# A change to a kernel

A Trainium2 kernel in Tile for eight cores. Each change is traced through the code before it is run; then its result is given, and at the end why.

## The inputs

From the reference program:

~~~python
kernel_name = 'mk_xattn_ffn_d1_seqx_r4_575066'
~~~

The reference program's inputs, by name, type and shape, before any split over the cores:

~~~text
x: bfloat16 [4, 1024, 256]
ctx_768: bfloat16 [4, 64, 192]
L0_xattn_Wq: bfloat16 [256, 256]
L0_xattn_bq: bfloat16 [256]
L0_xattn_Wk: bfloat16 [192, 256]
L0_xattn_bk: bfloat16 [256]
L0_xattn_Wv: bfloat16 [192, 256]
L0_xattn_bv: bfloat16 [256]
L0_xattn_Wo: bfloat16 [256, 256]
L0_xattn_bo: bfloat16 [256]
L0_ffn_gate_w: bfloat16 [8, 256]
L0_ffn_sh_gate: bfloat16 [512, 256]
L0_ffn_sh_up: bfloat16 [512, 256]
L0_ffn_sh_down: bfloat16 [256, 512]
L0_ffn_eg: bfloat16 [8, 512, 256]
L0_ffn_eu: bfloat16 [8, 512, 256]
L0_ffn_ed: bfloat16 [8, 256, 512]
~~~

## The kernel

This version passes the check below.

~~~python
import numpy as np
import ml_dtypes
import concourse.bass as bass
from concourse import mybir
from concourse.kernels.custom_comms.mesh import tile_mesh_allgather_device
BF = mybir.dt.bfloat16
F32 = mybir.dt.float32
ALU = mybir.AluOpType
ACT = mybir.ActivationFunctionType
AX = mybir.AxisListType
GROUPS = [list(range(8))]
EPS = 1e-5
CLAMP = 10000.0
def input_shard_spec():
    ab = ("core_a", "core_b")
    all3 = ("core_a", "core_b", "hbm")
    return {
        "x": (ab, "hbm", None),
        "ctx_768": (ab, None, None),
        "L0_ffn_eg": (all3, None, None),
        "L0_ffn_eu": (all3, None, None),
        "L0_ffn_ed": (all3, None, None),
    }
def _consts():
    c = np.zeros((128, 128 + 8 + 2 + 1024), np.float32)
    c[:, :128] = np.eye(128)
    p = np.arange(128)
    c[:, 128:136] = (p[:, None] // 16 == np.arange(8)[None, :])
    c[:, 136:138] = (p[:, None] // 64 == np.arange(2)[None, :])
    neg = np.zeros((16, 8, 128), np.float32)
    for hp in range(8):
        for q in range(128):
            neg[2 * hp + q // 64, hp, q] = -1.0
    c[:16, 138:] = neg.reshape(16, 1024)
    return c.astype(ml_dtypes.bfloat16)
def kernel(tc, ins, outs):
    nc = tc.nc
    out = outs[0]
    V, S, G, T, SY = nc.vector, nc.scalar, nc.gpsimd, nc.tensor, nc.sync
    x = ins["x"][0]
    ctx = ins["ctx_768"][0]
    with tc.sbuf_pool(name="w", bufs=1) as wp, tc.sbuf_pool(name="work", bufs=2) as kp, \
            tc.psum_pool(name="ps", bufs=1) as pp:
        def ps(name, bufs=6):
            return pp.tile([128, 512], F32, tag="mm", bufs=bufs, name=name)
        def pst(name):
            return pp.tile([128, 1024], BF, tag="tr", bufs=2, name=name)
        con = wp.tile([128, 1162], BF, name="con")
        ctab = nc.inline_tensor(_consts(), name="ctab")
        x_sb = wp.tile([128, 4, 256], BF, name="x_sb")
        SY.dma_start(out=x_sb[:], in_=x.rearrange("(p j) d -> p j d", j=4))
        S.dma_start(out=con[:], in_=ctab[:, :])
        ident = con[:, 0:128]
        mask8 = con[:, 128:136]
        mask2 = con[:, 136:138]
        negind = con[0:16, 138:1162].rearrange("p (h q) -> p h q", h=8)
        ctx2 = wp.tile([128, 192], BF, name="ctx2")
        S.dma_start(out=ctx2[0:64, :], in_=ctx)
        S.dma_start(out=ctx2[64:128, :], in_=ctx)
        weg = wp.tile([128, 4, 256], BF, name="weg")
        weu = wp.tile([128, 4, 256], BF, name="weu")
        wed = wp.tile([128, 2, 512], BF, name="wed")
        SY.dma_start(out=weg[:], in_=ins["L0_ffn_eg"][0].rearrange("(a p) d -> p a d", p=128))
        SY.dma_start(out=weu[:], in_=ins["L0_ffn_eu"][0].rearrange("(a p) d -> p a d", p=128))
        SY.dma_start(out=wed[:], in_=ins["L0_ffn_ed"][0].rearrange("(b p) h -> p b h", p=128))
        wq = wp.tile([128, 2, 256], BF, name="wq")
        S.dma_start(out=wq[:], in_=ins["L0_xattn_Wq"].rearrange("(b p) d -> p b d", p=128))
        wk = wp.tile([128, 2, 256], BF, name="wk")
        wv = wp.tile([128, 2, 256], BF, name="wv")
        for t, n in ((wk, "L0_xattn_Wk"), (wv, "L0_xattn_Wv")):
            S.dma_start(out=t[:, 0, :], in_=ins[n][0:128, :])
            S.dma_start(out=t[0:64, 1, :], in_=ins[n][128:192, :])
        wo = wp.tile([128, 2, 256], BF, name="wo")
        S.dma_start(out=wo[:], in_=ins["L0_xattn_Wo"].rearrange("(b p) d -> p b d", p=128))
        bqk = wp.tile([128, 4], BF, name="bqk")
        with nc.allow_non_contiguous_dma(reason="bias columns"):
            SY.dma_start(out=bqk[:, 0:2], in_=ins["L0_xattn_bq"].rearrange("(b p) -> p b", p=128))
            SY.dma_start(out=bqk[:, 2:4], in_=ins["L0_xattn_bk"].rearrange("(b p) -> p b", p=128))
        bvo = wp.tile([128, 2, 256], BF, name="bvo")
        SY.dma_start(out=bvo[:, 0, :], in_=ins["L0_xattn_bv"][:].unsqueeze(0).to_broadcast([128, 256]))
        SY.dma_start(out=bvo[:, 1, :], in_=ins["L0_xattn_bo"][:].unsqueeze(0).to_broadcast([128, 256]))
        gw = wp.tile([8, 256], BF, name="gw")
        SY.dma_start(out=gw[:], in_=ins["L0_ffn_gate_w"][:, :])
        sg = wp.tile([128, 4, 256], BF, name="sg")
        su = wp.tile([128, 4, 256], BF, name="su")
        sd = wp.tile([128, 2, 512], BF, name="sd")
        SY.dma_start(out=sg[:], in_=ins["L0_ffn_sh_gate"].rearrange("(a p) d -> p a d", p=128))
        SY.dma_start(out=su[:], in_=ins["L0_ffn_sh_up"].rearrange("(a p) d -> p a d", p=128))
        SY.dma_start(out=sd[:], in_=ins["L0_ffn_sh_down"].rearrange("(b p) h -> p b h", p=128))
        own = wp.tile([128, 3, 1024], BF, name="own")
        shw = wp.tile([128, 3, 1024], BF, name="shw")
        wall = wp.tile([128, 8, 3, 1024], BF, name="wall")
        def wtrans(dst, g_, u_, d_):
            for k, src in ((0, g_), (1, u_)):
                pt = pst("wt")
                for b in range(2):
                    for a in range(4):
                        o = b * 512 + a * 128
                        T.transpose(pt[:, o:o + 128], src[:, a, b * 128:(b + 1) * 128], ident)
                V.tensor_copy(dst[:, k, :], pt[:])
            pt = pst("wt")
            for a in range(4):
                for b in range(2):
                    o = a * 256 + b * 128
                    T.transpose(pt[:, o:o + 128], d_[:, b, a * 128:(a + 1) * 128], ident)
            S.copy(dst[:, 2, :], pt[:])
        wtrans(own, weg, weu, wed)
        tile_mesh_allgather_device(
            tc, wall[:].rearrange("p e k f -> p e (k f)"), own[:].rearrange("p k f -> p (k f)"),
            "R p f -> S p R f", replica_groups=GROUPS)
        epsc = wp.tile([128, 1], F32, name="epsc")
        G.memset(epsc[:], EPS)
        def layernorm_stats(src_tiles, name):
            st = kp.tile([128, 4, 6], F32, name=name + "st")
            mv = kp.tile([128, 4, 2], F32, name=name + "mv")
            rs = kp.tile([128, 4], F32, name=name + "rs")
            for j in range(4):
                V.bn_stats(st[:, j, :], src_tiles[:, j, :])
                V.bn_aggr(mv[:, j, :], st[:, j, :])
            S.activation(rs[:], mv[:, :, 1], ACT.Ln, bias=epsc[:])
            S.activation(rs[:], rs[:], ACT.Exp, scale=-0.5)
            return mv, rs
        mv, rs = layernorm_stats(x_sb, "l1")
        xn = wp.tile([128, 4, 256], BF, name="xn")
        for j in range(4):
            V.tensor_scalar(xn[:, j, :], x_sb[:, j, :], mv[:, j, 0:1], rs[:, j:j + 1],
                            ALU.subtract, ALU.mult)
        def transpose_act(src, name):
            dst = wp.tile([128, 2, 512], BF, name=name)
            pt = pst(name + "p")
            for b in range(2):
                for j in range(4):
                    o = b * 512 + j * 128
                    T.transpose(pt[:, o:o + 128], src[:, j, b * 128:(b + 1) * 128], ident)
            S.copy(dst[:].rearrange("p b t -> p (b t)"), pt[:])
            return dst
        xnT = transpose_act(xn, "xnT")
        ctxT = wp.tile([128, 2, 128], BF, name="ctxT")
        pt = pst("ctxp")
        T.transpose(pt[:, 0:128], ctx2[:, 0:128], ident)
        T.transpose(pt[0:64, 128:256], ctx2[:, 128:192], ident)
        V.tensor_copy(ctxT[:, 0, :], pt[:, 0:128])
        V.tensor_copy(ctxT[0:64, 1, :], pt[0:64, 128:256])
        kps = ps("kps")
        for b in range(2):
            T.matmul(kps[:, b * 64:(b + 1) * 64], wk[:, 0, b * 128:(b + 1) * 128], ctxT[:, 0, 0:64],
                     start=True, stop=False)
            T.matmul(kps[:, b * 64:(b + 1) * 64], wk[0:64, 1, b * 128:(b + 1) * 128], ctxT[0:64, 1, 0:64],
                     start=False, stop=True)
        kT = wp.tile([128, 2, 64], BF, name="kT")
        for b in range(2):
            V.tensor_scalar(kT[:, b, :], kps[:, b * 64:(b + 1) * 64], bqk[:, 2 + b:3 + b], None, ALU.add)
        KB = wp.tile([128, 2, 8, 64], BF, name="KB")
        for b in range(2):
            G.tensor_tensor(KB[:, b], kT[:, b, :].unsqueeze(1).to_broadcast([128, 8, 64]),
                            mask8.unsqueeze(2).to_broadcast([128, 8, 64]), ALU.mult)
        vps = ps("vps")
        T.matmul(vps[:, 0:256], ctxT[:, 0, :], wv[:, 0, :], start=True, stop=False)
        T.matmul(vps[:, 0:256], ctxT[0:64, 1, :], wv[0:64, 1, :], start=False, stop=True)
        v2 = wp.tile([128, 256], BF, name="v2")
        V.tensor_tensor(v2[:], vps[:, 0:256], bvo[:, 0, :], ALU.add)
        VB = wp.tile([128, 8, 2, 17], BF, name="VB")
        for h2 in range(2):
            G.tensor_scalar(VB[:, :, h2, 0:16], v2[:].rearrange("p (h t d) -> p h t d", h=8, t=2)[:, :, h2, :],
                            mask2[:, h2:h2 + 1], None, ALU.mult)
            G.tensor_copy(VB[:, :, h2, 16], mask2[:, h2:h2 + 1].to_broadcast([128, 8]))
        qT = wp.tile([128, 2, 512], BF, name="qT")
        for b in range(2):
            qp = ps("qp")
            for k in range(2):
                T.matmul(qp[:], wq[:, k, b * 128:(b + 1) * 128], xnT[:, k, :], start=(k == 0), stop=(k == 1))
            V.tensor_scalar(qT[:, b, :], qp[:], bqk[:, b:b + 1], 0.25, ALU.add, ALU.mult)
        mx = wp.tile([128, 4, 16], F32, name="mx")
        for j in range(4):
            for b in range(2):
                sp = ps("sp")
                T.matmul(sp[:], qT[:, b, j * 128:(j + 1) * 128], KB[:, b].rearrange("p h k -> p (h k)"),
                         start=True, stop=True)
                V.tensor_reduce(mx[:, j, b * 8:(b + 1) * 8], sp[:].rearrange("p (h k) -> p h k", h=8),
                                AX.X, ALU.max)
        mb = wp.tile([128, 4, 16], BF, name="mb")
        V.tensor_scalar(mb[:], mx[:], CLAMP, -CLAMP, ALU.min, ALU.max)
        mT = wp.tile([16, 512], BF, name="mT")
        pt = pst("mtp")
        for j in range(4):
            T.transpose(pt[0:16, j * 128:(j + 1) * 128], mb[:, j, :], ident)
        V.tensor_copy(mT[:], pt[0:16, 0:512])
        PT = wp.tile([128, 8, 512], BF, name="PT")
        for hp in range(8):
            b, i = hp // 4, hp % 4
            sp = ps("st")
            T.matmul(sp[:], KB[:, b].rearrange("p h k -> p (h k)")[:, i * 128:(i + 1) * 128], qT[:, b, :],
                     start=True, stop=True, skip_group_check=True)
            V.tensor_scalar(sp[:], sp[:], CLAMP, -CLAMP, ALU.min, ALU.max)
            T.matmul(sp[:], negind[:, hp, :], mT[:], start=False, stop=True, skip_group_check=True)
            S.activation(PT[:, hp, :], sp[:], ACT.Exp)
        xb = wp.tile([128, 4, 256], F32, name="xb")
        for j in range(4):
            G.tensor_tensor(xb[:, j, :], x_sb[:, j, :], bvo[:, 1, :], ALU.add)
        x1 = wp.tile([128, 4, 256], F32, name="x1")
        on = wp.tile([128, 4, 256], BF, name="on")
        for j in range(4):
            op = ps("op")
            ov = op[:, 0:272].rearrange("p (h c) -> p h c", c=17)
            for hp in range(8):
                T.matmul(op[:, hp * 34:(hp + 1) * 34], PT[:, hp, j * 128:(j + 1) * 128],
                         VB[:, hp].rearrange("p t d -> p (t d)"), start=True, stop=True)
            rc = kp.tile([128, 16], F32, name="rc")
            V.reciprocal(rc[:], ov[:, :, 16])
            V.tensor_tensor(on[:, j, :].rearrange("p (h d) -> p h d", d=16), ov[:, :, 0:16],
                            rc[:].unsqueeze(2).to_broadcast([128, 16, 16]), ALU.mult)
        oT = transpose_act(on, "oT")
        for j in range(4):
            ap_ = ps("ap_")
            for k in range(2):
                T.matmul(ap_[:, 0:256], oT[:, k, j * 128:(j + 1) * 128], wo[:, k, :], start=(k == 0), stop=(k == 1))
            V.tensor_tensor(x1[:, j, :], ap_[:, 0:256], xb[:, j, :], ALU.add)
        mv, rs = layernorm_stats(x1, "l2")
        x2 = wp.tile([128, 4, 256], F32, name="x2")
        x2h = wp.tile([128, 4, 256], BF, name="x2h")
        x2l = wp.tile([128, 4, 256], BF, name="x2l")
        for j in range(4):
            V.tensor_scalar(x2[:, j, :], x1[:, j, :], mv[:, j, 0:1], rs[:, j:j + 1], ALU.subtract, ALU.mult)
            S.copy(x2h[:, j, :], x2[:, j, :])
            G.tensor_tensor(x2l[:, j, :], x2[:, j, :], x2h[:, j, :], ALU.subtract)
        hT = transpose_act(x2h, "hT")
        lT = transpose_act(x2l, "lT")
        gwT = wp.tile([128, 2, 8], BF, name="gwT")
        pt = pst("gwp")
        for b in range(2):
            T.transpose(pt[:, b * 8:(b + 1) * 8], gw[:, b * 128:(b + 1) * 128], ident[0:8, 0:8])
        V.tensor_copy(gwT[:].rearrange("p b e -> p (b e)"), pt[:, 0:16])
        comb = wp.tile([128, 4, 8], F32, name="comb")
        lp = ps("lp")
        for j in range(4):
            n = 0
            for src in (hT, lT):
                for b in range(2):
                    T.matmul(lp[:, j * 8:(j + 1) * 8], src[:, b, j * 128:(j + 1) * 128], gwT[:, b, :],
                             start=(n == 0), stop=(n == 3))
                    n += 1
        lg = wp.tile([128, 4, 8], F32, name="lg")
        V.tensor_copy(lg[:].rearrange("p j e -> p (j e)"), lp[:, 0:32])
        m8 = wp.tile([128, 4, 8], F32, name="m8")
        for j in range(4):
            V.max(m8[:, j, :], lg[:, j, :])
        dl = wp.tile([128, 4, 8], F32, name="dl")
        V.tensor_tensor(dl[:], lg[:], m8[:, :, 0:1].to_broadcast([128, 4, 8]), ALU.subtract)
        S.activation(dl[:], dl[:], ACT.Exp)
        sel = wp.tile([128, 4, 8], F32, name="sel")
        V.tensor_tensor(sel[:], lg[:], m8[:, :, 1:2].to_broadcast([128, 4, 8]), ALU.is_ge)
        V.tensor_tensor(dl[:], dl[:], sel[:], ALU.mult)
        den = wp.tile([128, 4], F32, name="den")
        V.tensor_reduce(den[:], dl[:], AX.X, ALU.add)
        V.reciprocal(den[:], den[:])
        V.tensor_tensor(comb[:], dl[:], den[:].unsqueeze(2).to_broadcast([128, 4, 8]), ALU.mult)
        acc = x1
        for e in range(9):
            w_ = shw if e == 0 else wall[:, e - 1]
            if e == 0:
                wtrans(shw, sg, su, sd)
            hu = kp.tile([128, 4, 512], BF, name="hu")
            for a in range(4):
                gp = ps("gp")
                up = ps("up")
                for k, dst in ((0, gp), (1, up)):
                    for b in range(2):
                        o = b * 512 + a * 128
                        T.matmul(dst[:], w_[:, k, o:o + 128], hT[:, b, :], start=(b == 0), stop=(b == 1))
                si = kp.tile([128, 512], BF, name="si")
                S.activation(si[:], gp[:], ACT.Silu)
                V.tensor_tensor(hu[:, a, :], up[:], si[:], ALU.mult)
            for j in range(4):
                yp = ps("yp")
                for a in range(4):
                    T.matmul(yp[:, 0:256], hu[:, a, j * 128:(j + 1) * 128], w_[:, 2, a * 256:(a + 1) * 256],
                             start=(a == 0), stop=(a == 3))
                if e == 0:
                    V.tensor_tensor(acc[:, j, :], yp[:, 0:256], acc[:, j, :], ALU.add)
                else:
                    V.scalar_tensor_tensor(acc[:, j, :], yp[:, 0:256], comb[:, j, e - 1:e], acc[:, j, :],
                                           ALU.mult, ALU.add)
        ob = wp.tile([128, 1024], BF, name="ob")
        V.tensor_copy(ob[:], acc[:].rearrange("p j d -> p (j d)"))
        oall = wp.tile([128, 8, 1024], BF, name="oall")
        tile_mesh_allgather_device(tc, oall[:], ob[:], "R p f -> S p R f", replica_groups=GROUPS)
        SY.dma_start(out=out[:, :, :].flatten_outer_dims().rearrange("(r p j) d -> p r j d", r=8, p=128), in_=oall[:].rearrange("p r (j d) -> p r j d", j=4))
~~~

## The check

Each version is built for the chip and then run in the instruction-level simulator with its race detector on. The run must end, and the outputs must be finite and agree with the reference within bounds. A version can fail by a data race, a semaphore race, a deadlock, NaN or inf, wrong values, a read of memory that it has not written, or a refusal by the build. The simulator fills memory that was never written with NaN and refuses most reads of bytes that still belong to an earlier tile. Tile gives a tile its slot at its first write; tiles of one tag take their slots in the order in which the code first writes them, while other ready work may be reordered; a deadlock over slots is found when the kernel is built.

## Change 1, to the kernel above

~~~diff
--- before.py
+++ after.py
@@ -3,8 +3,14 @@
 import concourse.bass as bass
 from concourse import mybir
 from concourse.kernels.custom_comms.mesh import tile_mesh_allgather_device
+from concourse.libnrt import PhysicalAddress, get_dma_mask_from_physical, logical_to_physical_core_id
 BF = mybir.dt.bfloat16
 F32 = mybir.dt.float32
+F16 = mybir.dt.float16
+U16 = mybir.dt.uint16
+I32 = mybir.dt.int32
+NS = 960
+NENG = 2
 ALU = mybir.AluOpType
 ACT = mybir.ActivationFunctionType
 AX = mybir.AxisListType
@@ -32,25 +38,51 @@
         for q in range(128):
             neg[2 * hp + q // 64, hp, q] = -1.0
     c[:16, 138:] = neg.reshape(16, 1024)
-    return c.astype(ml_dtypes.bfloat16)
+    p2 = np.zeros((128, 128 + 128 + 8 + 2), np.float32)
+    p2[:, 0:128] = (p[:, None] < p[None, :])
+    p2[:, 128:256] = 1.0
+    p2[:, 256:264] = np.arange(8)
+    p2[:, 264] = p
+    p2[:, 265] = p + 128
+    return np.concatenate([c, p2], 1).astype(ml_dtypes.bfloat16)
+def _f32c():
+    c = np.zeros((128, 44), np.float32)
+    c[:, 0:3] = 64 * np.arange(1, 4)
+    c[:, 28:36] = 448 - 64 * np.arange(8)
+    c[:, 36:44] = 64 * np.arange(8)
+    c[:, 4:12] = 1
+    c[:, 12:28] = np.arange(16)
+    return c
 def kernel(tc, ins, outs):
     nc = tc.nc
     out = outs[0]
     V, S, G, T, SY = nc.vector, nc.scalar, nc.gpsimd, nc.tensor, nc.sync
+    pid = nc.sync.partition_id()
     x = ins["x"][0]
     ctx = ins["ctx_768"][0]
     with tc.sbuf_pool(name="w", bufs=1) as wp, tc.sbuf_pool(name="work", bufs=2) as kp, \
             tc.psum_pool(name="ps", bufs=1) as pp:
-        def ps(name, bufs=6):
+        def ps(name, bufs=5):
             return pp.tile([128, 512], F32, tag="mm", bufs=bufs, name=name)
         def pst(name):
             return pp.tile([128, 1024], BF, tag="tr", bufs=2, name=name)
-        con = wp.tile([128, 1162], BF, name="con")
+        con = wp.tile([128, 1428], BF, name="con")
         ctab = nc.inline_tensor(_consts(), name="ctab")
         x_sb = wp.tile([128, 4, 256], BF, name="x_sb")
         SY.dma_start(out=x_sb[:], in_=x.rearrange("(p j) d -> p j d", j=4))
         S.dma_start(out=con[:], in_=ctab[:, :])
         ident = con[:, 0:128]
+        ltri = con[:, 1162:1290]
+        ones = con[:, 1290:1418]
+        io8 = con[:, 1418:1426]
+        tokc = con[:, 1426:1428]
+        fctab = nc.inline_tensor(_f32c(), name="fctab")
+        ck = wp.tile([128, 44], F32, name="ck")
+        S.dma_start(out=ck[:], in_=fctab[:, :])
+        iotab = nc.inline_tensor(np.broadcast_to(np.arange(NS), (128, NS)).astype(np.float16), name="iotab")
+        iot = wp.tile([128, NS], F16, name="iot")
+        S.dma_start(out=iot[:], in_=iotab[:, :])
+        iofp = iot[:]
         mask8 = con[:, 128:136]
         mask2 = con[:, 136:138]
         negind = con[0:16, 138:1162].rearrange("p (h q) -> p h q", h=8)
@@ -230,58 +262,205 @@
         for b in range(2):
             T.transpose(pt[:, b * 8:(b + 1) * 8], gw[:, b * 128:(b + 1) * 128], ident[0:8, 0:8])
         V.tensor_copy(gwT[:].rearrange("p b e -> p (b e)"), pt[:, 0:16])
-        comb = wp.tile([128, 4, 8], F32, name="comb")
-        lp = ps("lp")
-        for j in range(4):
+        S.preload_act_table_set("silu_and_others")
+        oall = wp.tile([128, 8, 1024], BF, name="oall")
+        obs = wp.tile([128, 1024], BF, name="obs")
+        wtrans(shw, sg, su, sd)
+        def route(hh):
+            lp = ps("lp")
+            for j in range(2):
+                n = 0
+                for src in (hT, lT):
+                    for b in range(2):
+                        c = (2 * hh + j) * 128
+                        T.matmul(lp[:, j * 8:(j + 1) * 8], src[:, b, c:c + 128], gwT[:, b, :],
+                                 start=(n == 0), stop=(n == 3))
+                        n += 1
+            lg = kp.tile([128, 2, 8], F32, name="lg")
+            V.tensor_copy(lg[:].rearrange("p j e -> p (j e)"), lp[:, 0:16])
+            m8 = kp.tile([128, 2, 8], F32, name="m8")
+            ix = kp.tile([128, 2, 8], U16, name="ix")
+            for j in range(2):
+                V.max(m8[:, j, :], lg[:, j, :])
+                V.max_index(ix[:, j, :], m8[:, j, :], lg[:, j, :])
+            oh = kp.tile([128, 2, 2, 8], BF, name="oh")
+            for k in range(2):
+                V.tensor_tensor(oh[:, k], io8.unsqueeze(1).to_broadcast([128, 2, 8]),
+                                ix[:, :, k:k + 1].to_broadcast([128, 2, 8]), ALU.is_equal)
+            sel = kp.tile([128, 2, 8], BF, name="sel")
+            V.tensor_tensor(sel[:], oh[:, 0], oh[:, 1], ALU.add)
+            cn = ps("cn")
+            T.matmul(cn[:, 0:8], ltri, sel[:, 0, :], start=True, stop=True)
+            T.matmul(cn[:, 8:16], ltri, sel[:, 1, :], start=True, stop=False)
+            T.matmul(cn[:, 8:16], ones, sel[:, 0, :], start=False, stop=True)
+            T.matmul(cn[:, 16:24], ones, sel[:, 0, :], start=True, stop=False)
+            T.matmul(cn[:, 16:24], ones, sel[:, 1, :], start=False, stop=True)
+            nb4 = kp.tile([128, 8, 3], F32, name="nb4")
+            V.tensor_tensor(nb4[:], cn[:, 16:24].unsqueeze(2).to_broadcast([128, 8, 3]),
+                            ck[:, 0:3].unsqueeze(1).to_broadcast([128, 8, 3]), ALU.is_gt)
+            nb = kp.tile([128, 8], F32, name="nb")
+            V.tensor_reduce(nb[:], nb4[:], AX.X, ALU.add)
+            en = kp.tile([128, 8], F32, name="en")
+            V.tensor_tensor_scan(en[:], ck[:, 4:12], nb[:], 0.0, ALU.mult, ALU.add)
+            eb3 = kp.tile([1, 8, 7], F32, name="eb3")
+            V.tensor_tensor(eb3[:], en[0:1, 0:7].unsqueeze(1).to_broadcast([1, 8, 7]),
+                            ck[0:1, 12:20].unsqueeze(2).to_broadcast([1, 8, 7]), ALU.is_le)
+            eb = kp.tile([1, 8], I32, name="eb")
+            with nc.allow_low_precision(reason="small integers"):
+                V.tensor_reduce(eb[:], eb3[:], AX.X, ALU.add)
+            df = kp.tile([128, 8], F32, name="df")
+            V.tensor_tensor(df[:], en[:], nb[:], ALU.subtract)
+            V.scalar_tensor_tensor(df[:], df[:], 64.0, ck[:, 28:36], ALU.mult, ALU.add)
+            rk = cn[:, 0:16].rearrange("p (j e) -> p j e", j=2)
+            sl = kp.tile([128, 2, 8], F32, name="sl")
+            V.scalar_tensor_tensor(sl[:], rk, 64.0, df[:].unsqueeze(1).to_broadcast([128, 2, 8]), ALU.is_ge, ALU.mult)
+            V.tensor_tensor(sl[:], sl[:], rk, ALU.add)
+            V.tensor_tensor(sl[:], sl[:], ck[:, 36:44].unsqueeze(1).to_broadcast([128, 2, 8]), ALU.add)
+            pm = kp.tile([128, 2, 2, 8], F32, name="pm")
+            for k in range(2):
+                V.tensor_tensor(pm[:, k], oh[:, k], sl[:], ALU.mult)
+            pos = kp.tile([128, 2, 2], F32, name="pos")
+            V.tensor_reduce(pos[:], pm[:], AX.X, ALU.add)
+            P = kp.tile([128, 2, 2, NS], BF, name="P")
+            PP = kp.tile([128, 2, NS], BF, name="PP")
+            for j in range(2):
+                for k in range(2):
+                    V.tensor_scalar(P[:, k, j, :], iofp, pos[:, k, j:j + 1], None, ALU.is_equal)
+                V.tensor_tensor(PP[:, j, :], P[:, 0, j, :], P[:, 1, j, :], ALU.add)
+            wt = kp.tile([128, 2, 2, 3], BF, name="wt")
+            wf = kp.tile([128, 2, 2], F32, name="wf")
+            dl = kp.tile([128, 2], F32, name="dl")
+            V.tensor_tensor(dl[:], m8[:, :, 0], m8[:, :, 1], ALU.subtract)
+            S.activation(dl[:], dl[:], ACT.Tanh, scale=0.5)
+            V.tensor_scalar(wf[:, 0, :], dl[:], 0.5, 0.5, ALU.mult, ALU.add)
+            V.tensor_scalar(wf[:, 1, :], dl[:], -0.5, 0.5, ALU.mult, ALU.add)
+            V.tensor_copy(wt[:, :, :, 0], tokc.unsqueeze(1).to_broadcast([128, 2, 2]))
+            V.tensor_copy(wt[:, :, :, 1], wf[:])
+            V.tensor_tensor(wt[:, :, :, 2], wf[:], wt[:, :, :, 1], ALU.subtract)
+            return eb, P, PP, wt
+        def dispatch(hh, PP):
+            xg = kp.tile([128, 2, NS], BF, name="xg")
             n = 0
-            for src in (hT, lT):
-                for b in range(2):
-                    T.matmul(lp[:, j * 8:(j + 1) * 8], src[:, b, j * 128:(j + 1) * 128], gwT[:, b, :],
-                             start=(n == 0), stop=(n == 3))
-                    n += 1
-        lg = wp.tile([128, 4, 8], F32, name="lg")
-        V.tensor_copy(lg[:].rearrange("p j e -> p (j e)"), lp[:, 0:32])
-        m8 = wp.tile([128, 4, 8], F32, name="m8")
-        for j in range(4):
-            V.max(m8[:, j, :], lg[:, j, :])
-        dl = wp.tile([128, 4, 8], F32, name="dl")
-        V.tensor_tensor(dl[:], lg[:], m8[:, :, 0:1].to_broadcast([128, 4, 8]), ALU.subtract)
-        S.activation(dl[:], dl[:], ACT.Exp)
-        sel = wp.tile([128, 4, 8], F32, name="sel")
-        V.tensor_tensor(sel[:], lg[:], m8[:, :, 1:2].to_broadcast([128, 4, 8]), ALU.is_ge)
-        V.tensor_tensor(dl[:], dl[:], sel[:], ALU.mult)
-        den = wp.tile([128, 4], F32, name="den")
-        V.tensor_reduce(den[:], dl[:], AX.X, ALU.add)
-        V.reciprocal(den[:], den[:])
-        V.tensor_tensor(comb[:], dl[:], den[:].unsqueeze(2).to_broadcast([128, 4, 8]), ALU.mult)
-        acc = x1
-        for e in range(9):
-            w_ = shw if e == 0 else wall[:, e - 1]
-            if e == 0:
-                wtrans(shw, sg, su, sd)
-            hu = kp.tile([128, 4, 512], BF, name="hu")
-            for a in range(4):
+            for c in range(2):
+                for d in range(2):
+                    gp = ps("xgp")
+                    for j in range(2):
+                        T.matmul(gp[:, 0:480], x2h[:, 2 * hh + j, d * 128:(d + 1) * 128],
+                                 PP[:, j, c * 480:(c + 1) * 480], start=(j == 0), stop=(j == 1))
+                    if d == 0:
+                        S.copy(xg[:, d, c * 480:(c + 1) * 480], gp[:, 0:480])
+                    else:
+                        V.tensor_copy(xg[:, d, c * 480:(c + 1) * 480], gp[:, 0:480])
+            return xg
+        def slotinfo(P, wt):
+            si_ = ps("sli")
+            for pr in range(8):
+                m = 128 if pr < 7 else 64
+                n = 0
+                for j in range(2):
+                    for k in range(2):
+                        T.matmul(si_[0:m, pr * 4:pr * 4 + 3], P[:, k, j, pr * 128:pr * 128 + m],
+                                 wt[:, k, j, :], start=(n == 0), stop=(n == 3))
+                        n += 1
+            sv = kp.tile([128, 8, 4], F32, name="sv")
+            siv = si_[:, 0:32].rearrange("p (r c) -> p r c", c=4)
+            V.tensor_copy(sv[:, 0:7, 0:3], siv[:, 0:7, 0:3])
+            V.tensor_copy(sv[0:64, 7, 0:3], siv[0:64, 7, 0:3])
+            V.tensor_tensor(sv[:, 0:7, 3], sv[:, 0:7, 1], sv[:, 0:7, 2], ALU.add)
+            V.tensor_tensor(sv[0:64, 7, 3:4], sv[0:64, 7, 1:2], sv[0:64, 7, 2:3], ALU.add)
+            return sv
+        def shared(hh, acc):
+            hu = kp.tile([128, 4, 256], BF, name="hus")
+            for a2 in range(2):
                 gp = ps("gp")
                 up = ps("up")
                 for k, dst in ((0, gp), (1, up)):
-                    for b in range(2):
-                        o = b * 512 + a * 128
-                        T.matmul(dst[:], w_[:, k, o:o + 128], hT[:, b, :], start=(b == 0), stop=(b == 1))
+                    for a1 in range(2):
+                        a = a2 * 2 + a1
+                        for b in range(2):
+                            o = b * 512 + a * 128
+                            T.matmul(dst[:, a1 * 256:(a1 + 1) * 256], shw[:, k, o:o + 128],
+                                     hT[:, b, hh * 256:(hh + 1) * 256], start=(b == 0), stop=(b == 1))
                 si = kp.tile([128, 512], BF, name="si")
                 S.activation(si[:], gp[:], ACT.Silu)
-                V.tensor_tensor(hu[:, a, :], up[:], si[:], ALU.mult)
-            for j in range(4):
+                V.tensor_tensor(hu[:, a2 * 2:a2 * 2 + 2, :].rearrange("p a t -> p (a t)"), up[:], si[:], ALU.mult)
+            for j in range(2):
+                for a in range(4):
+                    T.matmul(acc[:, j * 256:(j + 1) * 256], hu[:, a, j * 128:(j + 1) * 128],
+                             shw[:, 2, a * 256:(a + 1) * 256], start=(j == 0 and a == 0), stop=False, skip_group_check=True)
+        def experts(hh, acc, eb, xg, sv):
+            _, evs = nc.values_load_multi_w_load_instructions(
+                eb[0:1, 0:8], engines=[mybir.EngineType.SP], min_val=0, max_val=7,
+                skip_runtime_bounds_check_because="sum of seven 0/1 terms")
+            wts = [wall[:, e] for e in range(8)]
+            for i in range(7):
+                wv_ = kp.tile([128, 3, 1024], BF, name="wov", bufs=5)
+                SY.dma_start(out=wv_[:].rearrange("p k f -> p (k f)"),
+                             in_=wall[:, bass.ds(evs[i], 1)].rearrange("p e k f -> p (e k f)"))
+                wts.append(wv_)
+            for pr in range(8):
+                m = 128 if pr < 7 else 64
+                gp = ps("gp")
+                up = ps("up")
+                gv = gp[:].rearrange("p (a s) -> p a s", a=4)
+                uv = up[:].rearrange("p (a s) -> p a s", a=4)
+                for q in range(m // 64):
+                    blk = pr * 2 + q
+                    for k, dst in ((0, gv), (1, uv)):
+                        for a in range(4):
+                            for b in range(2):
+                                o = b * 512 + a * 128
+                                T.matmul(dst[:, a, q * 64:(q + 1) * 64], wts[blk][:, k, o:o + 128],
+                                         xg[:, b, blk * 64:(blk + 1) * 64], start=(b == 0), stop=(b == 1))
+                hu = kp.tile([128, 4, 128], BF, name="hu")
+                si = kp.tile([128, 4, 128], BF, name="sie")
+                S.activation(si[:, :, 0:m], gv[:, :, 0:m], ACT.Silu)
+                V.tensor_tensor(hu[:, :, 0:m], uv[:, :, 0:m], si[:, :, 0:m], ALU.mult)
                 yp = ps("yp")
-                for a in range(4):
-                    T.matmul(yp[:, 0:256], hu[:, a, j * 128:(j + 1) * 128], w_[:, 2, a * 256:(a + 1) * 256],
-                             start=(a == 0), stop=(a == 3))
-                if e == 0:
-                    V.tensor_tensor(acc[:, j, :], yp[:, 0:256], acc[:, j, :], ALU.add)
-                else:
-                    V.scalar_tensor_tensor(acc[:, j, :], yp[:, 0:256], comb[:, j, e - 1:e], acc[:, j, :],
-                                           ALU.mult, ALU.add)
-        ob = wp.tile([128, 1024], BF, name="ob")
-        V.tensor_copy(ob[:], acc[:].rearrange("p j d -> p (j d)"))
-        oall = wp.tile([128, 8, 1024], BF, name="oall")
-        tile_mesh_allgather_device(tc, oall[:], ob[:], "R p f -> S p R f", replica_groups=GROUPS)
-        SY.dma_start(out=out[:, :, :].flatten_outer_dims().rearrange("(r p j) d -> p r j d", r=8, p=128), in_=oall[:].rearrange("p r (j d) -> p r j d", j=4))
+                for q in range(m // 64):
+                    for d in range(2):
+                        for a in range(4):
+                            o = a * 256 + d * 128
+                            T.matmul(yp[:, d * 128 + q * 64:d * 128 + (q + 1) * 64],
+                                     wts[pr * 2 + q][:, 2, o:o + 128],
+                                     hu[:, a, q * 64:(q + 1) * 64], start=(a == 0), stop=(a == 3))
+                yT = kp.tile([128, 2, 128], BF, name="yT")
+                V.tensor_copy(yT[:, :, 0:m], yp[:, 0:256].rearrange("p (d s) -> p d s", d=2)[:, :, 0:m])
+                yt = pst("yt")
+                for d in range(2):
+                    T.transpose(yt[0:m, d * 128:(d + 1) * 128], yT[:, d, 0:m], ident)
+                ys = kp.tile([128, 256], BF, name="ys")
+                S.activation(ys[0:m, :], yt[0:m, 0:256], ACT.Identity, scale=sv[0:m, pr, 3:4])
+                cm = kp.tile([128, 256], BF, name="cm")
+                V.tensor_scalar(cm[0:m, :], iofp[0:m, 0:256], sv[0:m, pr, 0:1], None, ALU.is_equal)
+                for j in range(2):
+                    T.matmul(acc[:, j * 256:(j + 1) * 256], cm[0:m, j * 128:(j + 1) * 128], ys[0:m, :],
+                             start=False, stop=(pr == 7), skip_group_check=True)
+        with tc.collective(replica_groups=GROUPS, shared_outs=[oall[:]], sems=2) as cc:
+            for hh in range(2):
+                acc = pp.tile([128, 512], F32, tag="acc", bufs=1, name="acc")
+                eb, P, PP, wt = route(hh)
+                shared(hh, acc)
+                xg = dispatch(hh, PP)
+                sv = slotinfo(P, wt)
+                experts(hh, acc, eb, xg, sv)
+                V.tensor_tensor(obs[:, hh * 512:(hh + 1) * 512], acc[:],
+                                x1[:, 2 * hh:2 * hh + 2, :].rearrange("p j d -> p (j d)"), ALU.add)
+                if True:
+                    for arm in tc.SwitchCoreId([mybir.EngineType.Pool], n=128):
+                        rank = arm.logical % 8
+                        ps_ = arm.pa.phys
+                        dst = logical_to_physical_core_id(arm.logical - rank, arm.node_id_4, trn_type="TRN2")
+                        free = get_dma_mask_from_physical(ps_, dst)
+                        mask = 0
+                        for e_ in [e_ for e_ in range(16) if free >> e_ & 1][:NENG]:
+                            mask |= 1 << e_
+                        pa = PhysicalAddress.from_phys(dst, node_id=arm.node_id_4)
+                        cc.remote_dma(oall[:, rank, hh * 512:(hh + 1) * 512], obs[:, hh * 512:(hh + 1) * 512],
+                                      remote_sem=cc.sems[hh], pid=pa.pnc, routing_id=pa.rid, dma_engine_mask=mask)
+                        if rank == 0:
+                            cc.wait_inc(cc.sems[hh], 8 * NENG, acquire=[oall[:]])
+                with tc.If(pid == 0):
+                    SY.dma_start(
+                        out=out[:, :, :].flatten_outer_dims().rearrange("(r p j) d -> p r j d", r=8, p=128)[:, :, 2 * hh:2 * hh + 2, :],
+                        in_=oall[:].rearrange("p r (j d) -> p r j d", j=4)[:, :, 2 * hh:2 * hh + 2, :])
~~~

### Trace

1. Hunks in order.
   - Constants: `con` grows to 1428 columns; `ck` [128,44] F32 and `iot` [128,960] F16 are new.
   - `ps` drops from 6 to 5 slots, and an `acc` PSUM tag with `bufs=1` appears.
   - `pid` is read on SP.
   - The dense expert loop is replaced by `route`, `dispatch`, `slotinfo`, `shared` and `experts`, run for two halves of 256 tokens.
   - New `kp` tags include `P`, `PP`, `xg` and `wov` (5 slots).
   - The final allgather becomes `cc.remote_dma` into rank 0's `oall` with two semaphores, and the output DMA sits under `tc.If(pid == 0)`.

2. PSUM space. `mm` takes 5 banks, `tr` 2 (1024 BF is 2 KiB) and `acc` 1. That makes 8, the whole 16 KiB per partition.

3. SBUF space, in bytes per partition.
   - `wp`: constants, inputs and weights through `sd` 25336, `own`+`shw` 12288, `wall` 49152, attention and norm tiles through `gwT` 44256, `oall`+`obs` 18432. Total about 149464.
   - `kp`: `P` 15360, `PP` 7680, `xg` 7680, `wov` 5×6144=30720, `hus` 4096, `si` 2048, `hu`+`sie` 4096, `yT`+`ys`+`cm` 3072, `sv` and small tiles about 3072. Total about 77824.
   - The sum is about 227288. The Trainium skill gives 224 KiB (229376) active, leaving 2088 spare; a sixth `wov` slot would not fit. It also gives about 208 KiB usable once the software descriptor ring is set aside, and the sum exceeds that by about 14 KiB. The printed lines issue no plain `G.dma_start`, and do not show whether that ring is reserved in this build. This stays open as the main risk.

4. Routing arithmetic. `nb` counts n>64, n>128 and n>192, so it is ceil(n/64)-1 for n≥1. With 512 assignments the overflow blocks total at most 7, giving 8+7=15 blocks, and `NS = 960` is 15×64. For expert e and rank r≥64, `sl` = r + 64·(exclusive sum) + 448 - 64e + 64e, so r=64 lands at 512 + 64·(exclusive sum). For r<64 it is 64e + r. There are no collisions.

5. Does `eb` stay within 0..7? It sums seven 0/1 terms `en[e] <= i`. An unused block yields at most 7, a valid `wall` index. `eb` is I32, reduced under `allow_low_precision`; small integers are exact.

6. `cn` accumulation. Columns 0:8 form one group; 8:16 runs start, then stop; then 16:24. No group is open when the next `start=True` clears the bank's bits, so finished data stays. `ltri[p,f] = p<f` gives the exclusive rank; `ones` adds tile 0's count for j=1.

7. Operand rules. `max_index` writes U16 `ix`, compared with BF `io8`. Scalars `pos` and `sv` are F32. `rk` is the only PSUM tensor in `sl`'s operations. GpSimd receives no PSUM operand. Values up to 959 are exact in F16, and tokens up to 255 are exact in BF16.

8. `slotinfo`, first and last trips. pr=0 writes 128 partitions, columns 0:3; pr=7 writes `si_[0:64, 28:31]`. Is a never-written column or row read? `siv[:, 0:7, 0:3]` skips column 3, and `siv[0:64, 7, 0:3]` skips rows 64 and up. `sv` column 3 is written by the two additions before `sv[0:m, pr, 3:4]`. All bytes read have a writer.

9. Empty slots. `PP` is zero there, so `xg` is zero, and the weight and token are 0. `cm` then adds a zero row to token 0: finite and harmless.

10. `acc` bits. `start=(j == 0 and a == 0)` clears the whole bank. Would j=1, which never sets start, add stale data? Its columns' bits are clear, so its first write overwrites and its later ones add. The cleared bits close that question. Expert matmuls follow with `start=False`. Other `start=True` matmuls target other banks. In half 1 the new `acc` tile waits for half 0's reader, the `obs` addition.

11. `experts`, middle and last trips. pr=4 uses blocks 8 and 9, `wts[8]` and `wts[9]`, the first two `wov` tiles. Loads i=5,6 wait for those tiles' last `yp` matmuls. Those need only earlier loads, so SP's in-order queue makes no cycle. pr=7 has m=64: `gv`, `uv` and `yp` are read only at `0:m`. Down weights at `a*256 + d*128` match the layout `wtrans` writes.

12. Slot cycles in `mm`. `gp`, `up` and `yp` need three of five slots; `lp`, `cn` and `sli` are freed after their copies or the `sl` operations. The two `tr` slots alternate over `yt`. PE never waits on a tile released only by later PE work.

13. Combine weights. tanh(dl/2)·0.5+0.5 equals the top-one softmax weight of two logits. The hi/lo BF split restores it in `sv`. Extra BF rounding of `yT` and `ys` is of the same order as rounding `hu`.

14. Remote writes. Each rank writes `oall[:, rank, hh*512:...]`, disjoint by rank and half. If each of the two masked engines adds one, eight senders give 16, matching `8 * NENG`. Each half has its own semaphore, so half 1 cannot satisfy half 0's wait. The output DMA for half 0 reads 0:512 while half 1 writes 512:1024. `acquire=[oall[:]]` gives Tile the edge to SP's read. `remote_dma` internals are not printed.

15. Only rank 0 waits and only `pid == 0` writes `out`. Other ranks never read their unwritten `oall`. The printed lines do not show which cores' outputs are compared.

16. Forecast. No race, cycle or unwritten read was found. The riskiest new access is the remote write into rank 0's `oall`, closed by `cc.wait_inc(cc.sems[hh], 8 * NENG, acquire=[oall[:]])`. The largest residual risk is a build refusal for SBUF space, as the total fits only if nearly all 224 KiB is available. A pass is expected, with moderate confidence.

Verdict before the run: it passes the check (chance of passing: 62 in 100).

### Result

The version was refused by the build.

~~~text
ValueError: Not enough space for pool "work" with 76 kb per partition, max_allocated=0 in MemoryType.SB. There was 61.84375 kb per partition left
Pool allocated at kernel.py:73
~~~

## Trying a fix

Step 3 found this fault: its 77824 bytes for `kp` are the message's 76 kb for pool "work", against 61.84375 kb (63328 bytes) left. A repair must save 14496 bytes. Second slots of `P`, `PP` and `xg` hold 7680 + 3840 + 3840 = 15360, all added by the change.

~~~diff
--- before.py
+++ after.py
@@ -322,6 +322,6 @@
             pos = kp.tile([128, 2, 2], F32, name="pos")
             V.tensor_reduce(pos[:], pm[:], AX.X, ALU.add)
-            P = kp.tile([128, 2, 2, NS], BF, name="P")
-            PP = kp.tile([128, 2, NS], BF, name="PP")
+            P = kp.tile([128, 2, 2, NS], BF, name="P", bufs=1)
+            PP = kp.tile([128, 2, NS], BF, name="PP", bufs=1)
             for j in range(2):
                 for k in range(2):
@@ -340,5 +340,5 @@
             return eb, P, PP, wt
         def dispatch(hh, PP):
-            xg = kp.tile([128, 2, NS], BF, name="xg")
+            xg = kp.tile([128, 2, NS], BF, name="xg", bufs=1)
             n = 0
             for c in range(2):
~~~

Pool "work" falls to 62464 bytes, 864 below what was left. Half 1's first writes of `P`, `PP` and `xg` now wait for half 0's matmuls in `slotinfo`, `dispatch` and `experts`. Those matmuls need nothing from half 1, and half 0's `mm` tiles come first, so no slot cycle arises. The refusal came before the rest was checked: the collective, `tc.If` and the dynamic loads may still hide a second fault. Chance of passing: 72 in 100.

The patched version passed the check.

The pass confirms that 15360 bytes saved are enough and that no second fault showed; the patched version was not run on a chip. The patch cures the shortage and keeps the routing. It gives up the second slots of `P`, `PP` and `xg`, so half 1 cannot fill them while half 0 still uses them. No run tested one hunk alone; by arithmetic all three reductions are needed. `PT`, 8192 bytes, is unread after attention and is another place to save (not run), though alone it is less than the 14496 bytes needed.

## Why change 1 failed

The deciding rule is the Trainium skill's SBUF page: of 224 KiB active per partition, 16 KiB goes to DMA-descriptor scratch, which leaves about 208.

With each tile padded to 32 bytes, `wp` takes 149504 bytes, which is 146 KiB. Added to what the build still had left, that gives a budget of 207.84375 KiB. The last 160 bytes are taken by something not printed.

The first kernel had the same budget. It fitted because the large `kp` tiles `P`, `PP`, `xg` and `wov` were absent.

On a chip. The build refuses this version, so no program exists and nothing reaches a chip.

The trace in hindsight. Step 3 went wrong in its conclusion. Its `kp` total was exact and its `wp` total only 40 bytes low (149464 against 149504). It cited 208 KiB usable and an excess of about 14 KiB, then left the result open because "The printed lines issue no plain `G.dma_start`". That treated it as possible that the scratch is reserved only when a kernel uses it. The Trainium skill's size table subtracts the 16 KiB with no such condition, so 227328 bytes against about 212992 pointed to a refusal before the run.

With the padded total, the spare against 224 KiB was 2048, not 2088. Step 16 named the space total as the largest residual risk, yet forecast a pass, although a build-time excess does not depend on the schedule. The patched version passed with only slot counts changed, so the check found no second fault behind this one.

To carry over. When a change adds SBUF tiles or slots, add all the SBUF pools that are open together in padded bytes, each tag times its slots, and compare the sum with about 208 KiB per partition, not 224, whether or not a DMA issued from GpSimd is visible in the code.
